# A change to a kernel

A Trainium2 kernel in Tile for eight cores. Each change is traced through the code before it is run; then its result is given, and at the end why.

## The inputs

From the reference program:

~~~python
kernel_name = 'mk_flamingo_gated_d1_seqx_r4_44239e'
~~~

The reference program's inputs, by name, type and shape, before any split over the cores:

~~~text
x: bfloat16 [16, 128, 256]
ctx_1024: bfloat16 [16, 128, 256]
g_xattn: bfloat16 [1]
g_ffn: bfloat16 [1]
L0_ffn_router_w: bfloat16 [256, 8]
L0_ffn_w1: bfloat16 [8, 256, 1024]
L0_ffn_b1: bfloat16 [8, 1024]
L0_ffn_w2: bfloat16 [8, 1024, 256]
L0_ffn_b2: bfloat16 [8, 256]
~~~

## The kernel

This version passes the check below.

~~~python
import numpy as np
import ml_dtypes
import concourse.bass as bass
import concourse.tile as tile
from concourse import libnrt, mybir
BF = mybir.dt.bfloat16
F32 = mybir.dt.float32
U32 = mybir.dt.uint32
I32 = mybir.dt.int32
ACTF = mybir.ActivationFunctionType
ALU = mybir.AluOpType
P = 128
D = 256
S = 128
NB = 2
E = 8
H = 1024
HC = 8
C = 128
BIG = 256.0
EPS = 1e-5
CORES = ("core_a", "core_b", "hbm")
def input_shard_spec():
    return {"x": (CORES, None, None), "ctx_1024": (CORES, None, None)}
def _tables():
    heads, hd = 16, 16
    half = hd // 2
    gam = 1.0 - np.exp(np.linspace(np.log(1.0 / 32.0), np.log(1.0 / 512.0), heads))
    base = (np.arange(0, hd, 2, dtype=np.float64) + 0.4 * hd) / (1.4 * hd)
    pos = np.arange(S, dtype=np.float64)
    scale = base[None, :] ** (pos / 512.0)[:, None]
    inv = 1.0 / 10000.0 ** (np.arange(half, dtype=np.float64) / half)
    ang = pos[:, None] * inv[None, :]
    sgn = np.tile(np.array([-1.0, 1.0]), half)
    dec = gam[None, :] ** (pos - 64.0)[:, None]
    out = []
    for down in (True, False):
        sc = 1.0 / scale if down else scale
        dc = 1.0 / dec if down else dec
        cos = np.repeat(np.cos(ang) * sc, 2, axis=-1)
        sin = np.repeat(np.sin(ang) * sc, 2, axis=-1) * sgn[None, :]
        out.append((dc[:, :, None] * cos[:, None, :]).reshape(S, D))
        out.append((dc[:, :, None] * sin[:, None, :]).reshape(S, D))
    return out
def _bf(a):
    return np.ascontiguousarray(a.astype(np.float32)).astype(ml_dtypes.bfloat16)
def _pack(cols):
    off, pos, parts = {}, 0, []
    for k, v in cols.items():
        off[k] = (pos, v.shape[1])
        parts.append(v)
        pos += v.shape[1]
        if pos % 2:
            parts.append(np.zeros((P, 1)))
            pos += 1
    return np.concatenate(parts, axis=1), off
def _consts():
    p = np.arange(P)
    ml = p % 64
    a = {}
    a["ident"] = np.eye(P)
    ev = ((p // 16) % 2 == 0).astype(np.float64)[:, None]
    a["even"] = np.concatenate([ev, 1.0 - ev], axis=1)
    a["causal"] = (ml[:, None] <= np.arange(64)[None, :]).astype(np.float64)
    a["bdiag"] = (p[:, None] // 16 == p[None, :] // 16).astype(np.float64)
    b = {}
    b["tri"] = (p[:, None] < p[None, :]).astype(np.float64) - BIG * np.eye(P)
    b["ones"] = np.ones((P, P))
    b["iotac"] = np.tile(np.arange(C, dtype=np.float64)[None, :], (P, 1)) - BIG
    b["iota8"] = np.tile(np.arange(E, dtype=np.float64)[None, :], (P, 1))
    return _pack(a), _pack(b)
def kernel(tc, ins, outs):
    nc = tc.nc
    (ca, offa), (cb, offb) = _consts()
    tabs = _tables()
    tk_dram = nc.inline_tensor(_bf(np.concatenate(tabs[0:2], axis=1)), name="rope_k")
    tq_dram = nc.inline_tensor(_bf(np.concatenate(tabs[2:4], axis=1)), name="rope_q")
    ca_dram = nc.inline_tensor(_bf(ca), name="const_a")
    cb_dram = nc.inline_tensor(_bf(cb), name="const_b")
    with tc.sbuf_pool(name="sb", bufs=1) as sb:
        fin = [sb.tile([P, D], BF, name=f"fin{b}") for b in range(NB)]
        with tc.manual_schedule():
            _compute(tc, sb, ins, fin, offa, offb, ca, cb, tk_dram, tq_dram, ca_dram, cb_dram)
        _gather(tc, sb, outs[0], fin)
def _gather(tc, sb, out, fin):
    nc = tc.nc
    every = [sb.tile([P, 8, D], BF, name=f"every{b}") for b in range(NB)]
    ov = out.rearrange("(r b) s d -> b s r d", r=8)
    with tc.collective(replica_groups=[list(range(8))], shared_outs=[every[0][:], every[1][:]], sems=4) as cc:
        for arm in tc.SwitchCoreId([mybir.EngineType.Pool, mybir.EngineType.SP], n=256):
            me = arm.logical % 8
            phys = [libnrt.logical_to_physical_core_id(arm.logical - me + r, arm.node_id_4, trn_type="TRN2") for r in range(8)]
            assert phys[me] == arm.pa.phys
            mask = [libnrt.get_dma_mask_from_physical(p, phys[0]) for p in phys]
            full = max(bin(m).count("1") for m in mask)
            far = [int(bin(m).count("1") < full) for m in mask]
            if me == 0:
                cc.wait_entry_barrier(synchronizes=[every[0][:], every[1][:]])
                for b in range(NB):
                    nc.sync.dma_start(out=ov[b, :, 0, :], in_=fin[b][:])
                for f in range(2):
                    for b in range(NB):
                        rs_ = [r for r in range(1, 8) if far[r] == f]
                        lo, hi = rs_[0], rs_[-1] + 1
                        assert rs_ == list(range(lo, hi))
                        cc.wait_inc(cc.sems[2 * f + b], sum(bin(mask[r]).count("1") for r in rs_), acquire=[every[b][:, lo:hi, :]])
                        nc.sync.dma_start(out=ov[b, :, lo:hi, :], in_=every[b][:, lo:hi, :])
            else:
                pa = libnrt.PhysicalAddress.from_phys(phys[0], node_id=arm.node_id_4)
                for b in range(NB):
                    cc.remote_dma(every[b][:, me, :], fin[b][:], remote_sem=cc.sems[2 * far[me] + b], pid=pa.pnc, routing_id=pa.rid,
                                  dma_engine_mask=mask[me])
def _compute(tc, sb, ins, fin, offa, offb, ca, cb, tk_dram, tq_dram, ca_dram, cb_dram):
    nc = tc.nc
    x, ctx = ins["x"], ins["ctx_1024"]
    xs = sb.tile([P, NB, D], BF, name="xs")
    nc.sync.dma_start(out=xs[:], in_=x.rearrange("b s d -> s b d"))
    tk = sb.tile([P, 2, D], BF, name="tk")
    nc.scalar.dma_start(out=tk[:], in_=tk_dram[:].rearrange("p (a d) -> p a d", a=2))
    gx = sb.tile([P, 2], BF, name="gx")
    nc.sync.dma_start(out=gx[:, 0:1], in_=ins["g_xattn"].rearrange("(o n) -> o n", o=1).to_broadcast([P, 1]))
    cx = sb.tile([P, NB, D], BF, name="cx")
    nc.scalar.dma_start(out=cx[:], in_=ctx.rearrange("b s d -> s b d"))
    cat = sb.tile([P, ca.shape[1]], BF, name="cat")
    nc.sync.dma_start(out=cat[:], in_=ca_dram[:])
    tq = sb.tile([P, 2, D], BF, name="tq")
    nc.scalar.dma_start(out=tq[:], in_=tq_dram[:].rearrange("p (a d) -> p a d", a=2))
    wr = sb.tile([P, 2, E], BF, name="wr")
    b1r = sb.tile([P, P], BF, name="b1r")
    cbt = sb.tile([P, cb.shape[1]], BF, name="cbt")
    b2 = sb.tile([E, D], BF, name="b2")
    nc.vector.memset(b1r[64:128, :], 0.0)
    nc.gpsimd.dma_start(out=wr[:], in_=ins["L0_ffn_router_w"].rearrange("(c p) e -> p c e", p=P))
    nc.gpsimd.dma_start(out=cbt[:], in_=cb_dram[:])
    nc.sync.dma_start(out=gx[:, 1:2], in_=ins["g_ffn"].rearrange("(o n) -> o n", o=1).to_broadcast([P, 1]))
    nc.gpsimd.dma_start(out=b1r[0:64, :], in_=ins["L0_ffn_b1"].rearrange("e (c p) -> (e c) p", p=P))
    nc.gpsimd.dma_start(out=b2[:], in_=ins["L0_ffn_b2"][:, :])
    w1, w2 = [], []
    for e in range(E):
        w1t = sb.tile([P, 2, H], BF, name=f"w1_{e}")
        nc.sync.dma_start(out=w1t[:], in_=ins["L0_ffn_w1"][e].rearrange("(c p) h -> p c h", p=P))
        w2t = sb.tile([P, HC, D], BF, name=f"w2_{e}")
        nc.sync.dma_start(out=w2t[:], in_=ins["L0_ffn_w2"][e].rearrange("(c p) d -> p c d", p=P))
        w1.append(w1t)
        w2.append(w2t)
    def cv(k):
        if k in offa:
            o, n = offa[k]
            return cat[:, o:o + n]
        o, n = offb[k]
        return cbt[:, o:o + n]
    nc.scalar.preload_act_table(ACTF.Gelu)
    dum = sb.tile([P, P], BF, name="dum")
    nc.vector.memset(dum[:], 0.0)
    mhalf = sb.tile([P, NB], F32, name="mhalf")
    nc.gpsimd.memset(mhalf[:], -0.5)
    hbuf, ybuf = [], []
    for t in range(2):
        hbuf.append(sb.tile([P, HC, C], BF, name=f"hT{t}"))
        ybuf.append(sb.tile([P, 2, C], BF, name=f"yT{t}"))
    def spin(bank, n, w=512):
        for _ in range(n):
            nc.tensor.matmul(bank[:, 0:w], lhsT=dum[:], rhs=dum[:, 0:1].to_broadcast([P, w]), start=True, stop=True, skip_group_check=True)
    tg = sb.tile([P, 2], F32, name="tg")
    nc.scalar.activation(tg[:, 0:1], gx[:, 0:1], ACTF.Tanh)
    bst = sb.tile([P, NB, 6], F32, name="bst")
    mv = sb.tile([P, NB, 2], F32, name="mv")
    rs = sb.tile([P, NB], F32, name="rs")
    ve = sb.tile([P, NB], F32, name="ve")
    rsg = sb.tile([P, NB], F32, name="rsg")
    for b in range(NB):
        nc.vector.bn_stats(bst[:, b, :], xs[:, b, :])
    for b in range(NB):
        nc.vector.bn_aggr(mv[:, b, :], bst[:, b, :])
    nc.vector.tensor_scalar(ve[:], mv[:, :, 1], EPS, None, ALU.add)
    nc.gpsimd.tensor_tensor(rs[:], ve[:], mhalf[:], ALU.pow)
    nc.gpsimd.tensor_tensor(rsg[:], rs[:], tg[:, 0:1].to_broadcast([P, NB]), ALU.mult)
    ev = sb.tile([P, 2], F32, name="ev")
    nc.gpsimd.tensor_copy(ev[:], cv("even"))
    def pairs(ap):
        return ap.rearrange("p (i two) -> p i two", two=2)
    def rope(pr, src, tab, b):
        nc.vector.tensor_tensor(pr[b][:, 0, :], src, tab[:, 0, :], ALU.mult)
        nc.vector.tensor_tensor(pairs(pr[b][:, 1, :]), pairs(src)[:, :, ::-1], pairs(tab[:, 1, :]), ALU.mult)
    kp = [sb.tile([P, 2, D], BF, name=f"kp{b}") for b in range(NB)]
    qp = [sb.tile([P, 2, D], BF, name=f"qp{b}") for b in range(NB)]
    xc = [sb.tile([P, D], BF, name=f"xc{b}") for b in range(NB)]
    for b in range(NB):
        rope(kp, cx[:, b, :], tk, b)
    for b in range(NB):
        nc.vector.tensor_scalar(xc[b][:], xs[:, b, :], mv[:, b, 0:1], rsg[:, b:b + 1], ALU.subtract, ALU.mult)
        rope(qp, xc[b][:], tq, b)
    kT = sb.tile([P, 4, P], BF, name="kT")
    qT = [sb.tile([P, 2, 2, P], BF, name=f"qT{b}") for b in range(NB)]
    sm = [sb.tile([P, 8, 64], BF, name=f"sm{r}") for r in range(4)]
    stt = sb.tile([P, 4, P], BF, name="stt")
    x1 = [sb.tile([P, D], BF, name=f"x1_{b}") for b in range(NB)]
    bst2 = sb.tile([P, NB, 6], F32, name="bst2")
    mv2 = sb.tile([P, NB, 2], F32, name="mv2")
    rs2 = sb.tile([P, NB], F32, name="rs2")
    ve2 = sb.tile([P, NB], F32, name="ve2")
    whl = sb.tile([P, 2, 2, E], BF, name="whl")
    with tc.psum_pool(name="psa", bufs=1) as psa:
        sps = [psa.tile([P, 8, 64], F32, name=f"sps{r}", tag="s", bufs=4) for r in range(4)]
        o = [psa.tile([P, D], F32, name=f"o{b}", tag=f"o{b}") for b in range(NB)]
        def tp(k, shape, nm, dt=F32):
            return psa.tile(shape, dt, name=nm, tag=f"tp{k}")
        def flat(r):
            return sps[r][:].rearrange("p a n -> p (a n)")
        def turn(dst, pr, c):
            cs = slice(c * P, (c + 1) * P)
            nc.tensor.matmul(dst, lhsT=pr[:, 0, cs], rhs=cv("ident"), start=True, stop=False)
            nc.tensor.matmul(dst, lhsT=pr[:, 1, cs], rhs=cv("ident"), start=False, stop=True)
        spin(flat(3), 8)
        tpk = tp(0, [P, 4, P], "tpk")
        for b in range(NB):
            for c in range(2):
                turn(tpk[:, 2 * b + c, :], kp[b], c)
        nc.scalar.copy(kT[:], tpk[:])
        st = tp(1, [P, 4, P], "st")
        for b in range(NB):
            for c in range(2):
                cs = slice(c * P, (c + 1) * P)
                nc.tensor.matmul(st[:, 2 * b + c, :], lhsT=kp[b][0:64, 0, cs], rhs=cx[0:64, b, cs], start=True, stop=False)
                nc.tensor.matmul(st[:, 2 * b + c, :], lhsT=kp[b][0:64, 1, cs], rhs=cx[0:64, b, cs], start=False, stop=True)
        nc.scalar.copy(stt[:], st[:])
        nc.gpsimd.tensor_tensor(stt[:], stt[:], cv("bdiag").unsqueeze(1).to_broadcast([P, 4, P]), ALU.mult)
        for b in range(NB):
            nc.tensor.matmul(o[b][:], lhsT=cv("ident"), rhs=xs[:, b, :], start=True, stop=False, skip_group_check=True)
        spin(flat(3), 3)
        tpq = [tp(b, [P, 2, P], f"tpq{b}") for b in range(NB)]
        for b in range(NB):
            for c in range(2):
                turn(tpq[b][:, c, :], qp[b], c)
        nc.scalar.activation(qT[0][:, :, 0, :], tpq[0][:], ACTF.Copy, scale=ev[:, 0:1])
        nc.vector.tensor_scalar(qT[1][:, :, 1, :], tpq[1][:], ev[:, 1:2], None, ALU.mult)
        nc.scalar.activation(qT[1][:, :, 0, :], tpq[1][:], ACTF.Copy, scale=ev[:, 0:1])
        nc.vector.tensor_scalar(qT[0][:, :, 1, :], tpq[0][:], ev[:, 1:2], None, ALU.mult)
        spin(flat(3), 5)
        for r in range(4):
            for bc in range(4):
                for blk in range(2):
                    nc.tensor.matmul(
                        sps[r][64 * blk:64 * blk + 64, 2 * bc:2 * bc + 2, :],
                        lhsT=kT[32 * r:32 * r + 32, bc, 64 * blk:64 * blk + 64],
                        rhs=qT[bc // 2][32 * r:32 * r + 32, bc % 2, :, 64 * blk:64 * blk + 64],
                        start=True, stop=True)
        for b in range(NB):
            for c in range(2):
                for par in range(2):
                    nc.tensor.matmul(o[b][64:128, c * P:(c + 1) * P], lhsT=qT[b][:, c, par, 64:128], rhs=stt[:, 2 * b + c, :],
                                     start=False, stop=False, skip_group_check=True)
        cau = cv("causal").unsqueeze(1).to_broadcast([P, 8, 64])
        for r in (1, 2):
            nc.scalar.copy(sm[r][:], sps[r][:])
        for r in (0, 3):
            nc.vector.tensor_tensor(sm[r][:], sps[r][:], cau, ALU.mult)
        nc.gpsimd.tensor_tensor(sm[1][:, 0:4, :], sm[1][:, 0:4, :], cau[:, 0:4, :], ALU.mult)
        nc.vector.tensor_tensor(sm[1][:, 4:8, :], sm[1][:, 4:8, :], cau[:, 4:8, :], ALU.mult)
        nc.vector.tensor_tensor(sm[2][:], sm[2][:], cau, ALU.mult)
        for t in range(2):
            nc.gpsimd.memset(ybuf[t][:], 0.0)
        nc.gpsimd.memset(hbuf[(E - 1) % 2][:], 0.0)
        def attend(rows):
            for r in rows:
                for b in range(NB):
                    for c in range(2):
                        for par in range(2):
                            h = c * 8 + r * 2 + par
                            for blk in range(2):
                                nc.tensor.matmul(
                                    o[b][64 * blk:64 * blk + 64, h * 16:h * 16 + 16],
                                    lhsT=sm[r][64 * blk:64 * blk + 64, 2 * (2 * b + c) + par, :],
                                    rhs=cx[64 * blk:64 * blk + 64, b, h * 16:h * 16 + 16],
                                    start=False, stop=True, skip_group_check=True)
        attend((0, 3))
        wm = tp(0, [P, E], "wm")
        for c in range(2):
            nc.tensor.matmul(wm[:], lhsT=cv("ones"), rhs=wr[:, c, :], start=(c == 0), stop=(c == 1))
        b1p = tp(1, [P, P], "b1p", BF)
        nc.tensor.transpose(b1p[:], b1r[:], cv("ident"))
        b1T = sb.tile([P, P], F32, name="b1T")
        wmm = sb.tile([P, E], F32, name="wmm")
        wcf = sb.tile([P, 2, E], F32, name="wcf")
        nc.scalar.copy(b1T[:], b1p[:])
        nc.scalar.activation(tg[:, 1:2], gx[:, 1:2], ACTF.Tanh)
        nc.scalar.activation(wmm[:], wm[:], ACTF.Copy, scale=1.0 / D)
        nc.gpsimd.tensor_tensor(wcf[:], wr[:], wmm[:].unsqueeze(1).to_broadcast([P, 2, E]), ALU.subtract)
        nc.gpsimd.tensor_copy(whl[:, 0, :, :], wcf[:])
        nc.gpsimd.tensor_tensor(whl[:, 1, :, :], wcf[:], whl[:, 0, :, :], ALU.subtract)
        attend((1, 2))
        for b in range(NB):
            nc.scalar.copy(x1[b][:], o[b][:])
        for b in range(NB):
            nc.vector.bn_stats(bst2[:, b, :], o[b][:])
        spin(flat(0), 1)
        for b in range(NB):
            nc.vector.bn_aggr(mv2[:, b, :], bst2[:, b, :])
        nc.vector.tensor_scalar(ve2[:], mv2[:, :, 1], EPS, None, ALU.add)
        nc.gpsimd.tensor_tensor(rs2[:], ve2[:], mhalf[:], ALU.pow)
        xn = [sb.tile([P, D], BF, name=f"xn{b}") for b in range(NB)]
        xtp = [tp(b, [P, 2, P], f"xtp{b}", BF) for b in range(NB)]
        x1T = [sb.tile([P, 2, P], BF, name=f"x1T{b}") for b in range(NB)]
        for b in range(NB):
            for c in range(2):
                nc.tensor.transpose(xtp[b][:, c, :], x1[b][:, c * P:(c + 1) * P], cv("ident"))
            nc.scalar.copy(x1T[b][:], xtp[b][:])
        spin(flat(0), 1)
        lg = tp(0, [P, NB, E], "lg")
        for b in range(NB):
            k = 0
            for c in range(2):
                for hl in range(2):
                    nc.tensor.matmul(lg[:, b, :], lhsT=x1T[b][:, c, :], rhs=whl[:, hl, c, :], start=(k == 0), stop=(k == 3))
                    k += 1
        ops = [psa.tile([P, D], F32, name=f"ops{b}", tag=f"o{b}") for b in range(NB)]
        for b in range(NB):
            nc.tensor.matmul(ops[b][:], lhsT=cv("ident"), rhs=x1[b][:], start=True, stop=False, skip_group_check=True)
        spin(flat(0), 2)
        m8 = sb.tile([P, NB, 8], F32, name="m8")
        i8 = sb.tile([P, NB, 8], U32, name="i8")
        for b in range(NB):
            nc.vector.max(m8[:, b, :], lg[:, b, :])
        for b in range(NB):
            nc.vector.max_index(i8[:, b, :], m8[:, b, :], lg[:, b, :])
        s12 = sb.tile([P, NB, 2, E], BF, name="s12")
        nc.vector.tensor_tensor(s12[:], cv("iota8").unsqueeze(1).unsqueeze(1).to_broadcast([P, NB, 2, E]),
                                i8[:, :, 0:2].unsqueeze(3).to_broadcast([P, NB, 2, E]), ALU.is_equal)
        rk = tp(1, [P, NB, E], "rk")
        for k in range(2):
            nc.tensor.matmul(rk[:, 0, :], lhsT=cv("tri"), rhs=s12[:, 0, k, :], start=(k == 0), stop=(k == 1))
        for k in range(2):
            nc.tensor.matmul(rk[:, 1, :], lhsT=cv("ones"), rhs=s12[:, 0, k, :], start=(k == 0), stop=False)
        for k in range(2):
            nc.tensor.matmul(rk[:, 1, :], lhsT=cv("tri"), rhs=s12[:, 1, k, :], start=False, stop=(k == 1))
        ct = psa.tile([1, E], F32, name="ct", tag="s", bufs=4)
        for k in range(4):
            nc.tensor.matmul(ct[:], lhsT=cv("ones")[:, 0:1], rhs=s12[:, k // 2, k % 2, :], start=(k == 0), stop=(k == 3))
        rkm = sb.tile([P, NB, E], BF, name="rkm")
        spin(flat(0), 2)
        for b in range(NB):
            nc.vector.tensor_scalar(xn[b][:], x1[b][:], mv2[:, b, 0:1], rs2[:, b:b + 1], ALU.subtract, ALU.mult)
        nc.vector.tensor_copy(rkm[:], rk[:])
        dl = sb.tile([P, NB], F32, name="dl")
        nc.gpsimd.tensor_tensor(dl[:], m8[:, :, 0], m8[:, :, 1], ALU.subtract)
        nc.gpsimd.tensor_tensor(dl[:], dl[:], rs2[:], ALU.mult)
        th = sb.tile([P, NB], F32, name="th")
        nc.scalar.activation(th[:], dl[:], ACTF.Tanh, scale=0.5)
        wt = sb.tile([P, NB, 2], F32, name="wt")
        nc.gpsimd.tensor_scalar(wt[:, :, 0], th[:], 0.5, 0.5, ALU.mult, ALU.add)
        nc.gpsimd.tensor_scalar(wt[:, :, 1], th[:], -0.5, 0.5, ALU.mult, ALU.add)
        nc.gpsimd.tensor_scalar(wt[:], wt[:], tg[:, 1:2], None, ALU.mult)
        d12 = sb.tile([P, NB, 2, E], F32, name="d12")
        nc.gpsimd.tensor_tensor(d12[:], s12[:], wt[:].unsqueeze(3).to_broadcast([P, NB, 2, E]), ALU.mult)
        gt = sb.tile([P, NB, E], BF, name="gt")
        nc.gpsimd.tensor_tensor(gt[:], d12[:, :, 0, :], d12[:, :, 1, :], ALU.add)
        n_reg, k_reg = {}, {}
        for eng in (nc.tensor, nc.scalar, nc.vector):
            k_reg[eng] = {v: eng.alloc_register(f"k{v}") for v in (1, 2, 4, P)}
            for v, r in k_reg[eng].items():
                eng.reg_mov(r, v)
            n_reg[eng] = [eng.alloc_register(f"n{e}") for e in range(E)]
        def shapes(eng, e, want):
            k, n = k_reg[eng], n_reg[eng][e]
            regs = [eng.shape_register(len(want) * e + i) for i in range(len(want))]
            one = (k[1], k[1])
            pats = []
            for w in want:
                if w == "row":
                    pats.append([(k[1], n), one, one, one])
                elif w == "same":
                    pats.append([(0, n), one, one, one])
                else:
                    pats.append([(k[1], n), (k[P], k[w]), one, one])
            eng.move_shape(regs, pats)
            return regs
        pes, xds, pts, gsl, hTs, yTs, ytp, yss = ([None] * E for _ in range(8))
        reg_pe, reg_act, reg_dve = ([None] * E for _ in range(3))
        def sel(e):
            pes[e] = sb.tile([P, NB, C], BF, name="pe", bufs=4)
            nc.vector.tensor_tensor(pes[e][:], cv("iotac").unsqueeze(1).to_broadcast([P, NB, C]),
                                    rkm[:, :, e:e + 1].to_broadcast([P, NB, C]), ALU.is_equal)
        def disp(e):
            xd = tp(0, [P, 2, C], "xd")
            xds[e] = sb.tile([P, 2, C], BF, name="xds", bufs=2)
            for c in range(2):
                for b in range(NB):
                    dst, src = xd[:, c, :], pes[e][:, b, :]
                    if e:
                        dst, src = dst.shape_from_register(reg_pe[e][0]), src.shape_from_register(reg_pe[e][0])
                    nc.tensor.matmul(dst, lhsT=xn[b][:, c * P:(c + 1) * P], rhs=src, start=(b == 0), stop=(b == 1))
            dst, src = xds[e][:], xd[:]
            if e:
                dst, src = dst.shape_from_register(reg_act[e][1]), src.shape_from_register(reg_act[e][1])
            nc.scalar.activation(dst, src, ACTF.Copy)
        def turn_sel(e):
            pg = tp(1, [P, NB * P // 2 + 4], "pg")
            ptp, gs = pg[:, 0:P].bitcast(BF), pg[:, P:P + 1]
            for b in range(NB):
                nc.tensor.transpose(ptp[:, b * P:(b + 1) * P], pes[e][:, b, :], cv("ident"))
            for b in range(NB):
                nc.tensor.matmul(gs, lhsT=pes[e][:, b, :], rhs=gt[:, b, e:e + 1], start=(b == 0), stop=(b == 1))
            gsl[e] = sb.tile([P, 1], F32, name="gsl", bufs=3)
            nc.vector.tensor_copy(gsl[e][:], gs)
            pts[e] = sb.tile([P, NB * P], BF, name="pts", bufs=3)
            nc.vector.tensor_copy(pts[e][:], ptp)
        def mm1(e):
            row, same = reg_pe[e]
            hTs[e] = hbuf[e % 2]
            for half in range(2):
                hp = psa.tile([P, 4, C], F32, name="hp", tag="s", bufs=4)
                by_act = e < E - 1
                for q in range(4):
                    hc = half * 4 + q
                    i = e * HC + hc
                    dst = hp[:, q, :].shape_from_register(row)
                    if not by_act:
                        nc.tensor.matmul(dst, lhsT=b1r[:], rhs=cv("ident")[:, i:i + 1].to_broadcast([P, C]).shape_from_register(same), start=True, stop=False)
                    for c in range(2):
                        nc.tensor.matmul(dst, lhsT=w1[e][:, c, hc * P:(hc + 1) * P], rhs=xds[e][:, c, :].shape_from_register(row), start=(by_act and c == 0), stop=(c == 1))
                if by_act:
                    for q in range(4):
                        nc.scalar.activation(hTs[e][:, half * 4 + q, :].shape_from_register(reg_act[e][2]), hp[:, q, :].shape_from_register(reg_act[e][2]), ACTF.Gelu, bias=b1T[:, e * HC + half * 4 + q:e * HC + half * 4 + q + 1])
                    continue
                nc.scalar.activation(hTs[e][:, half * 4:half * 4 + 4, :].shape_from_register(reg_act[e][0]), hp[:].shape_from_register(reg_act[e][0]), ACTF.Gelu)
        def mm2(e):
            row = reg_pe[e][0]
            y = psa.tile([P, 2, C], F32, name="y", tag="s", bufs=4)
            for c in range(2):
                for hc in range(HC):
                    nc.tensor.matmul(y[:, c, :].shape_from_register(row), lhsT=w2[e][:, hc, c * P:(c + 1) * P], rhs=hTs[e][:, hc, :].shape_from_register(row),
                                     start=(hc == 0), stop=(hc == HC - 1))
            yTs[e] = ybuf[e % 2]
            nc.vector.tensor_copy(yTs[e][:].shape_from_register(reg_dve[e][0]), y[:].shape_from_register(reg_dve[e][0]))
        def mm2_last(e):
            yss[e] = sb.tile([P, D], BF, name="ys", bufs=2)
            for c in range(2):
                cs = slice(c * P, (c + 1) * P)
                y = psa.tile([P, P], F32, name="yl", tag="s", bufs=4)
                for hc in range(HC):
                    nc.tensor.matmul(y[:], lhsT=hTs[e][:, hc, :], rhs=w2[e][:, hc, cs], start=(hc == 0), stop=(hc == HC - 1))
                nc.vector.tensor_scalar(yss[e][:, cs], y[:], gsl[e][:], None, ALU.mult)
        def turn_y(e):
            ytp = psa.tile([P, D], BF, name="ytp", tag="s", bufs=4)
            for c in range(2):
                nc.tensor.transpose(ytp[:, c * P:(c + 1) * P], yTs[e][:, c, :], cv("ident"))
            yss[e] = sb.tile([P, D], BF, name="ys", bufs=2)
            nc.vector.tensor_scalar(yss[e][:], ytp[:], gsl[e][:], None, ALU.mult)
        def comb(e):
            for b in range(NB):
                nc.tensor.matmul(ops[b][:], lhsT=pts[e][:, b * P:(b + 1) * P], rhs=yss[e][:], start=False, stop=(e == E - 1), skip_group_check=True)
        def regs(e):
            reg_pe[e] = shapes(nc.tensor, e, ("row", "same"))
            reg_act[e] = shapes(nc.scalar, e, (4, 2, "row"))
            reg_dve[e] = shapes(nc.vector, e, (2,))
        sel(0)
        cni = sb.tile([1, E], I32, name="cni")
        nc.vector.tensor_scalar(cni[:], ct[:], 1.0, float(C), ALU.max, ALU.min)
        disp(0)
        for eng in (nc.tensor, nc.scalar, nc.vector):
            eng.load(n_reg[eng], cni[0:1, :])
        sel(1)
        regs(0)
        for e in range(E + 2):
            if e + 1 < E:
                regs(e + 1)
                disp(e + 1)
            if e + 2 < E:
                sel(e + 2)
            if e < E:
                mm1(e)
            if 2 <= e <= E:
                turn_y(e - 2)
            if e < E:
                turn_sel(e)
            if 1 <= e < E:
                mm2(e - 1)
            elif e == E:
                mm2_last(e - 1)
            if e >= 2:
                comb(e - 2)
            if e == 2:
                gtp = tp(1, [E, NB * P], "gtp", BF)
                for b in range(NB):
                    nc.tensor.transpose(gtp[:, b * P:(b + 1) * P], gt[:, b, :], cv("ident"))
                gT = sb.tile([E, NB * P], BF, name="gT")
                nc.scalar.copy(gT[:], gtp[:])
            if e == 3:
                for b in range(NB):
                    nc.tensor.matmul(ops[b][:], lhsT=gT[:, b * P:(b + 1) * P], rhs=b2[:], start=False, stop=False, skip_group_check=True)
        nc.scalar.copy(fin[0][:], ops[0][:])
        nc.vector.tensor_copy(fin[1][:], ops[1][:])
~~~

## The check

Each version is built for the chip and then run in the instruction-level simulator with its race detector on. The run must end, and the outputs must be finite and agree with the reference within bounds. A version can fail by a data race, a semaphore race, a deadlock, NaN or inf, wrong values, a read of memory that it has not written, or a refusal by the build. The simulator fills memory that was never written with NaN and refuses most reads of bytes that still belong to an earlier tile. Tile gives a tile its slot at its first write; tiles of one tag take their slots in the order in which the code first writes them, while other ready work may be reordered; a deadlock over slots is found when the kernel is built. The race detector takes semaphore waits and drains, with what follows from them, as order. Queue order serves between TensorE's matmuls and transposes, except in the row-tile case below; on another engine it does not order a compute instruction's write after an earlier compute instruction's read, whatever the distance. It also counts as data races, when nothing orders them, two engines on one PSUM bank and 32-partition quadrant, reads included; two matmuls from different row tiles of one tiling mode into one bank and quadrant; and two Pool instructions in which different Q7 cores both read or both write the same 16 partitions, the cores being counted from each operand's start partition. A wait on an engine's compute instruction covers its earlier compute instructions. Most reads of SBUF or PSUM bytes last written under another tensor's name are refused, padding included.

## Change 1, to the kernel above

~~~diff
--- before.py
+++ after.py
@@ -74,13 +74,13 @@
     (ca, offa), (cb, offb) = _consts()
     tabs = _tables()
     tk_dram = nc.inline_tensor(_bf(np.concatenate(tabs[0:2], axis=1)), name="rope_k")
-    tq_dram = nc.inline_tensor(_bf(np.concatenate(tabs[2:4], axis=1)), name="rope_q")
+    ca = np.concatenate([ca] + tabs[2:4], axis=1)
     ca_dram = nc.inline_tensor(_bf(ca), name="const_a")
     cb_dram = nc.inline_tensor(_bf(cb), name="const_b")
     with tc.sbuf_pool(name="sb", bufs=1) as sb:
         fin = [sb.tile([P, D], BF, name=f"fin{b}") for b in range(NB)]
         with tc.manual_schedule():
-            _compute(tc, sb, ins, fin, offa, offb, ca, cb, tk_dram, tq_dram, ca_dram, cb_dram)
+            _compute(tc, sb, ins, fin, offa, offb, ca, cb, tk_dram, ca_dram, cb_dram)
         _gather(tc, sb, outs[0], fin)
 def _gather(tc, sb, out, fin):
     nc = tc.nc
@@ -110,7 +110,7 @@
                 for b in range(NB):
                     cc.remote_dma(every[b][:, me, :], fin[b][:], remote_sem=cc.sems[2 * far[me] + b], pid=pa.pnc, routing_id=pa.rid,
                                   dma_engine_mask=mask[me])
-def _compute(tc, sb, ins, fin, offa, offb, ca, cb, tk_dram, tq_dram, ca_dram, cb_dram):
+def _compute(tc, sb, ins, fin, offa, offb, ca, cb, tk_dram, ca_dram, cb_dram):
     nc = tc.nc
     x, ctx = ins["x"], ins["ctx_1024"]
     xs = sb.tile([P, NB, D], BF, name="xs")
@@ -118,13 +118,12 @@
     tk = sb.tile([P, 2, D], BF, name="tk")
     nc.scalar.dma_start(out=tk[:], in_=tk_dram[:].rearrange("p (a d) -> p a d", a=2))
     gx = sb.tile([P, 2], BF, name="gx")
-    nc.sync.dma_start(out=gx[:, 0:1], in_=ins["g_xattn"].rearrange("(o n) -> o n", o=1).to_broadcast([P, 1]))
     cx = sb.tile([P, NB, D], BF, name="cx")
-    nc.scalar.dma_start(out=cx[:], in_=ctx.rearrange("b s d -> s b d"))
+    nc.sync.dma_start(out=cx[:], in_=ctx.rearrange("b s d -> s b d"))
+    nc.scalar.dma_start(out=gx[:, 0:1], in_=ins["g_xattn"].rearrange("(o n) -> o n", o=1).to_broadcast([P, 1]))
     cat = sb.tile([P, ca.shape[1]], BF, name="cat")
+    tq = cat[:, ca.shape[1] - 2 * D:].rearrange("p (a d) -> p a d", a=2)
     nc.sync.dma_start(out=cat[:], in_=ca_dram[:])
-    tq = sb.tile([P, 2, D], BF, name="tq")
-    nc.scalar.dma_start(out=tq[:], in_=tq_dram[:].rearrange("p (a d) -> p a d", a=2))
     wr = sb.tile([P, 2, E], BF, name="wr")
     b1r = sb.tile([P, P], BF, name="b1r")
     cbt = sb.tile([P, cb.shape[1]], BF, name="cbt")
@@ -132,17 +131,21 @@
     nc.vector.memset(b1r[64:128, :], 0.0)
     nc.gpsimd.dma_start(out=wr[:], in_=ins["L0_ffn_router_w"].rearrange("(c p) e -> p c e", p=P))
     nc.gpsimd.dma_start(out=cbt[:], in_=cb_dram[:])
-    nc.sync.dma_start(out=gx[:, 1:2], in_=ins["g_ffn"].rearrange("(o n) -> o n", o=1).to_broadcast([P, 1]))
+    nc.scalar.dma_start(out=gx[:, 1:2], in_=ins["g_ffn"].rearrange("(o n) -> o n", o=1).to_broadcast([P, 1]))
     nc.gpsimd.dma_start(out=b1r[0:64, :], in_=ins["L0_ffn_b1"].rearrange("e (c p) -> (e c) p", p=P))
-    nc.gpsimd.dma_start(out=b2[:], in_=ins["L0_ffn_b2"][:, :])
-    w1, w2 = [], []
-    for e in range(E):
-        w1t = sb.tile([P, 2, H], BF, name=f"w1_{e}")
-        nc.sync.dma_start(out=w1t[:], in_=ins["L0_ffn_w1"][e].rearrange("(c p) h -> p c h", p=P))
-        w2t = sb.tile([P, HC, D], BF, name=f"w2_{e}")
-        nc.sync.dma_start(out=w2t[:], in_=ins["L0_ffn_w2"][e].rearrange("(c p) d -> p c d", p=P))
-        w1.append(w1t)
-        w2.append(w2t)
+    w1 = [sb.tile([P, 2, H], BF, name=f"w1_{e}") for e in range(E)]
+    w2 = [sb.tile([P, HC, D], BF, name=f"w2_{e}") for e in range(E)]
+    def load1(e):
+        nc.sync.dma_start(out=w1[e][:], in_=ins["L0_ffn_w1"][e].rearrange("(c p) h -> p c h", p=P))
+    def load2(e, parts=1):
+        n = HC // parts
+        for i in range(parts):
+            nc.sync.dma_start(out=w2[e][:, i * n:(i + 1) * n, :], in_=ins["L0_ffn_w2"][e].rearrange("(c p) d -> p c d", p=P)[:, i * n:(i + 1) * n, :])
+    load1(0)
+    for e in range(1, E):
+        load1(e)
+        load2(e - 1)
+    load2(E - 1, 4)
     def cv(k):
         if k in offa:
             o, n = offa[k]
@@ -153,7 +156,7 @@
     dum = sb.tile([P, P], BF, name="dum")
     nc.vector.memset(dum[:], 0.0)
     mhalf = sb.tile([P, NB], F32, name="mhalf")
-    nc.gpsimd.memset(mhalf[:], -0.5)
+    nc.vector.memset(mhalf[:], -0.5)
     hbuf, ybuf = [], []
     for t in range(2):
         hbuf.append(sb.tile([P, HC, C], BF, name=f"hT{t}"))
@@ -175,6 +178,7 @@
     nc.vector.tensor_scalar(ve[:], mv[:, :, 1], EPS, None, ALU.add)
     nc.gpsimd.tensor_tensor(rs[:], ve[:], mhalf[:], ALU.pow)
     nc.gpsimd.tensor_tensor(rsg[:], rs[:], tg[:, 0:1].to_broadcast([P, NB]), ALU.mult)
+    nc.gpsimd.dma_start(out=b2[:], in_=ins["L0_ffn_b2"][:, :])
     ev = sb.tile([P, 2], F32, name="ev")
     nc.gpsimd.tensor_copy(ev[:], cv("even"))
     def pairs(ap):
@@ -189,10 +193,11 @@
         rope(kp, cx[:, b, :], tk, b)
     for b in range(NB):
         nc.vector.tensor_scalar(xc[b][:], xs[:, b, :], mv[:, b, 0:1], rsg[:, b:b + 1], ALU.subtract, ALU.mult)
+    for b in range(NB):
         rope(qp, xc[b][:], tq, b)
     kT = sb.tile([P, 4, P], BF, name="kT")
     qT = [sb.tile([P, 2, 2, P], BF, name=f"qT{b}") for b in range(NB)]
-    sm = [sb.tile([P, 8, 64], BF, name=f"sm{r}") for r in range(4)]
+    sm = [[sb.tile([P, 8, 64], BF, name=f"sm{b}{c}") for c in range(2)] for b in range(NB)]
     stt = sb.tile([P, 4, P], BF, name="stt")
     x1 = [sb.tile([P, D], BF, name=f"x1_{b}") for b in range(NB)]
     bst2 = sb.tile([P, NB, 6], F32, name="bst2")
@@ -201,12 +206,12 @@
     ve2 = sb.tile([P, NB], F32, name="ve2")
     whl = sb.tile([P, 2, 2, E], BF, name="whl")
     with tc.psum_pool(name="psa", bufs=1) as psa:
-        sps = [psa.tile([P, 8, 64], F32, name=f"sps{r}", tag="s", bufs=4) for r in range(4)]
+        sps = [[psa.tile([P, 8, 64], F32, name=f"sps{b}{c}", tag="s", bufs=4) for c in range(2)] for b in range(NB)]
         o = [psa.tile([P, D], F32, name=f"o{b}", tag=f"o{b}") for b in range(NB)]
         def tp(k, shape, nm, dt=F32):
             return psa.tile(shape, dt, name=nm, tag=f"tp{k}")
         def flat(r):
-            return sps[r][:].rearrange("p a n -> p (a n)")
+            return sps[r // 2][r % 2][:].rearrange("p a n -> p (a n)")
         def turn(dst, pr, c):
             cs = slice(c * P, (c + 1) * P)
             nc.tensor.matmul(dst, lhsT=pr[:, 0, cs], rhs=cv("ident"), start=True, stop=False)
@@ -232,48 +237,40 @@
         for b in range(NB):
             for c in range(2):
                 turn(tpq[b][:, c, :], qp[b], c)
-        nc.scalar.activation(qT[0][:, :, 0, :], tpq[0][:], ACTF.Copy, scale=ev[:, 0:1])
-        nc.vector.tensor_scalar(qT[1][:, :, 1, :], tpq[1][:], ev[:, 1:2], None, ALU.mult)
-        nc.scalar.activation(qT[1][:, :, 0, :], tpq[1][:], ACTF.Copy, scale=ev[:, 0:1])
-        nc.vector.tensor_scalar(qT[0][:, :, 1, :], tpq[0][:], ev[:, 1:2], None, ALU.mult)
-        spin(flat(3), 5)
-        for r in range(4):
-            for bc in range(4):
+        for par in range(2):
+            nc.scalar.activation(qT[0][:, :, par, :], tpq[0][:], ACTF.Copy, scale=ev[:, par:par + 1])
+            nc.vector.tensor_scalar(qT[1][:, :, par, :], tpq[1][:], ev[:, par:par + 1], None, ALU.mult)
+        spin(flat(3), 3)
+        for b in range(NB):
+            for c in range(2):
                 for blk in range(2):
-                    nc.tensor.matmul(
-                        sps[r][64 * blk:64 * blk + 64, 2 * bc:2 * bc + 2, :],
-                        lhsT=kT[32 * r:32 * r + 32, bc, 64 * blk:64 * blk + 64],
-                        rhs=qT[bc // 2][32 * r:32 * r + 32, bc % 2, :, 64 * blk:64 * blk + 64],
-                        start=True, stop=True)
-        for b in range(NB):
+                    for r in range(4):
+                        nc.tensor.matmul(
+                            sps[b][c][64 * blk:64 * blk + 64, 2 * r:2 * r + 2, :],
+                            lhsT=kT[32 * r:32 * r + 32, 2 * b + c, 64 * blk:64 * blk + 64],
+                            rhs=qT[b][32 * r:32 * r + 32, c, :, 64 * blk:64 * blk + 64],
+                            start=True, stop=True)
             for c in range(2):
                 for par in range(2):
                     nc.tensor.matmul(o[b][64:128, c * P:(c + 1) * P], lhsT=qT[b][:, c, par, 64:128], rhs=stt[:, 2 * b + c, :],
                                      start=False, stop=False, skip_group_check=True)
         cau = cv("causal").unsqueeze(1).to_broadcast([P, 8, 64])
-        for r in (1, 2):
-            nc.scalar.copy(sm[r][:], sps[r][:])
-        for r in (0, 3):
-            nc.vector.tensor_tensor(sm[r][:], sps[r][:], cau, ALU.mult)
-        nc.gpsimd.tensor_tensor(sm[1][:, 0:4, :], sm[1][:, 0:4, :], cau[:, 0:4, :], ALU.mult)
-        nc.vector.tensor_tensor(sm[1][:, 4:8, :], sm[1][:, 4:8, :], cau[:, 4:8, :], ALU.mult)
-        nc.vector.tensor_tensor(sm[2][:], sm[2][:], cau, ALU.mult)
-        for t in range(2):
-            nc.gpsimd.memset(ybuf[t][:], 0.0)
-        nc.gpsimd.memset(hbuf[(E - 1) % 2][:], 0.0)
-        def attend(rows):
-            for r in rows:
-                for b in range(NB):
-                    for c in range(2):
-                        for par in range(2):
-                            h = c * 8 + r * 2 + par
-                            for blk in range(2):
-                                nc.tensor.matmul(
-                                    o[b][64 * blk:64 * blk + 64, h * 16:h * 16 + 16],
-                                    lhsT=sm[r][64 * blk:64 * blk + 64, 2 * (2 * b + c) + par, :],
-                                    rhs=cx[64 * blk:64 * blk + 64, b, h * 16:h * 16 + 16],
-                                    start=False, stop=True, skip_group_check=True)
-        attend((0, 3))
+        for b in range(NB):
+            nc.scalar.copy(sm[b][1][:], sps[b][1][:])
+        nc.vector.tensor_tensor(sm[0][0][:], sps[0][0][:], cau, ALU.mult)
+        nc.gpsimd.tensor_tensor(sm[0][1][:, 0:4, :], sm[0][1][:, 0:4, :], cau[:, 0:4, :], ALU.mult)
+        nc.vector.tensor_tensor(sm[0][1][:, 4:8, :], sm[0][1][:, 4:8, :], cau[:, 4:8, :], ALU.mult)
+        nc.vector.tensor_tensor(sm[1][0][:], sps[1][0][:], cau, ALU.mult)
+        nc.vector.tensor_tensor(sm[1][1][:], sm[1][1][:], cau, ALU.mult)
+        def attend(b, c):
+            for g in (4, 5, 6, 7, 0, 1, 2, 3):
+                h = c * 8 + g
+                for blk in range(2):
+                    nc.tensor.matmul(
+                        o[b][64 * blk:64 * blk + 64, h * 16:h * 16 + 16],
+                        lhsT=sm[b][c][64 * blk:64 * blk + 64, g, :],
+                        rhs=cx[64 * blk:64 * blk + 64, b, h * 16:h * 16 + 16],
+                        start=False, stop=True, skip_group_check=True)
         wm = tp(0, [P, E], "wm")
         for c in range(2):
             nc.tensor.matmul(wm[:], lhsT=cv("ones"), rhs=wr[:, c, :], start=(c == 0), stop=(c == 1))
@@ -288,24 +285,32 @@
         nc.gpsimd.tensor_tensor(wcf[:], wr[:], wmm[:].unsqueeze(1).to_broadcast([P, 2, E]), ALU.subtract)
         nc.gpsimd.tensor_copy(whl[:, 0, :, :], wcf[:])
         nc.gpsimd.tensor_tensor(whl[:, 1, :, :], wcf[:], whl[:, 0, :, :], ALU.subtract)
-        attend((1, 2))
-        for b in range(NB):
-            nc.scalar.copy(x1[b][:], o[b][:])
-        for b in range(NB):
-            nc.vector.bn_stats(bst2[:, b, :], o[b][:])
+        xtp, x1T = [None] * NB, [None] * NB
+        attend(0, 0)
+        attend(0, 1)
+        nc.scalar.copy(x1[0][:], o[0][:])
+        attend(1, 0)
+        nc.vector.bn_stats(bst2[:, 0, :], x1[0][:])
+        def turn_x1(b):
+            xtp[b] = tp(b, [P, 2, P], f"xtp{b}", BF)
+            x1T[b] = sb.tile([P, 2, P], BF, name=f"x1T{b}")
+            for c in range(2):
+                nc.tensor.transpose(xtp[b][:, c, :], x1[b][:, c * P:(c + 1) * P], cv("ident"))
+            nc.scalar.copy(x1T[b][:], xtp[b][:])
+        attend(1, 1)
+        turn_x1(0)
+        nc.scalar.copy(x1[1][:], o[1][:])
+        nc.vector.bn_aggr(mv2[:, 0, :], bst2[:, 0, :])
+        nc.vector.bn_stats(bst2[:, 1, :], x1[1][:])
         spin(flat(0), 1)
-        for b in range(NB):
-            nc.vector.bn_aggr(mv2[:, b, :], bst2[:, b, :])
+        turn_x1(1)
+        spin(flat(0), 1)
+        nc.vector.bn_aggr(mv2[:, 1, :], bst2[:, 1, :])
         nc.vector.tensor_scalar(ve2[:], mv2[:, :, 1], EPS, None, ALU.add)
+        ngm = sb.tile([P, 1], F32, name="ngm")
+        nc.gpsimd.tensor_scalar(ngm[:], mv2[:, 1, 0:1], -1.0, None, ALU.mult)
         nc.gpsimd.tensor_tensor(rs2[:], ve2[:], mhalf[:], ALU.pow)
         xn = [sb.tile([P, D], BF, name=f"xn{b}") for b in range(NB)]
-        xtp = [tp(b, [P, 2, P], f"xtp{b}", BF) for b in range(NB)]
-        x1T = [sb.tile([P, 2, P], BF, name=f"x1T{b}") for b in range(NB)]
-        for b in range(NB):
-            for c in range(2):
-                nc.tensor.transpose(xtp[b][:, c, :], x1[b][:, c * P:(c + 1) * P], cv("ident"))
-            nc.scalar.copy(x1T[b][:], xtp[b][:])
-        spin(flat(0), 1)
         lg = tp(0, [P, NB, E], "lg")
         for b in range(NB):
             k = 0
@@ -338,8 +343,10 @@
             nc.tensor.matmul(ct[:], lhsT=cv("ones")[:, 0:1], rhs=s12[:, k // 2, k % 2, :], start=(k == 0), stop=(k == 3))
         rkm = sb.tile([P, NB, E], BF, name="rkm")
         spin(flat(0), 2)
-        for b in range(NB):
-            nc.vector.tensor_scalar(xn[b][:], x1[b][:], mv2[:, b, 0:1], rs2[:, b:b + 1], ALU.subtract, ALU.mult)
+        nmr = sb.tile([P, 1], F32, name="nmr")
+        nc.gpsimd.tensor_tensor(nmr[:], ngm[:], rs2[:, 1:2], ALU.mult)
+        nc.vector.tensor_scalar(xn[0][:], x1[0][:], mv2[:, 0, 0:1], rs2[:, 0:1], ALU.subtract, ALU.mult)
+        nc.scalar.activation(xn[1][:], x1[1][:], ACTF.Identity, bias=nmr[:], scale=rs2[:, 1:2])
         nc.vector.tensor_copy(rkm[:], rk[:])
         dl = sb.tile([P, NB], F32, name="dl")
         nc.gpsimd.tensor_tensor(dl[:], m8[:, :, 0], m8[:, :, 1], ALU.subtract)
@@ -434,12 +441,12 @@
             nc.vector.tensor_copy(yTs[e][:].shape_from_register(reg_dve[e][0]), y[:].shape_from_register(reg_dve[e][0]))
         def mm2_last(e):
             yss[e] = sb.tile([P, D], BF, name="ys", bufs=2)
-            for c in range(2):
-                cs = slice(c * P, (c + 1) * P)
-                y = psa.tile([P, P], F32, name="yl", tag="s", bufs=4)
-                for hc in range(HC):
-                    nc.tensor.matmul(y[:], lhsT=hTs[e][:, hc, :], rhs=w2[e][:, hc, cs], start=(hc == 0), stop=(hc == HC - 1))
-                nc.vector.tensor_scalar(yss[e][:, cs], y[:], gsl[e][:], None, ALU.mult)
+            y = [psa.tile([P, P], F32, name=f"yl{c}", tag="s", bufs=4) for c in range(2)]
+            for hc in range(HC):
+                for c in range(2):
+                    nc.tensor.matmul(y[c][:], lhsT=hTs[e][:, hc, :], rhs=w2[e][:, hc, c * P:(c + 1) * P], start=(hc == 0), stop=(hc == HC - 1))
+            for c in range(2):
+                nc.vector.tensor_scalar(yss[e][:, c * P:(c + 1) * P], y[c][:], gsl[e][:], None, ALU.mult)
         def turn_y(e):
             ytp = psa.tile([P, D], BF, name="ytp", tag="s", bufs=4)
             for c in range(2):
~~~

### Trace

1. Hunks in the diff's order.
- `kernel`: `tq_dram` goes; `ca` gains the two query rope tables as its last 512 columns.
- `_compute` signature: `tq_dram` leaves the parameters.
- First loads: `cx` moves to the sync queue and `gx[:, 0:1]` to the scalar queue; `tq` becomes a view of `cat`.
- Weights: `gx[:, 1:2]` moves to scalar; `w1`/`w2` are loaded by `load1`/`load2`, with `w2[7]` in four parts.
- `mhalf` memset moves from Pool to Vector; the `b2` load moves after the `rsg` op.
- The rope loop is split in two.
- `sm` and `sps` are indexed by `[b][c]` instead of `r`; `flat` follows (tag `s`, 4 bufs).
- Scores, causal mask and `attend` are reordered; the memsets of `ybuf` and `hbuf[1]` are removed.
- `x1`, statistics and transposes are interleaved per `b`; `ngm` is new.
- `xn[1]` moves to the Scalar engine, with new `nmr`.
- `mm2_last` uses two `yl` tiles with `hc` as the outer loop.

2. Packed constants. `_pack` gives ident 128, even 2, causal 64, bdiag 128, all even, so 322 columns. `offa` is formed before the concatenation, so its offsets stand. The new width is 834, and `cat[:, ca.shape[1] - 2 * D:]` starts at 834 - 512 = 322. The byte offset is 644, legal for bf16. `tabs[2:4]` are [128, 256] each, giving `[P, 2, 256]`. The view holds the former tables, written under the name `cat`.

3. Loads. `load1(0)`, then for e = 1..7 `load1(e)` and `load2(e - 1)`, then `load2(7, 4)`. Is any `w2` missed? The loop covers 0..6, and the tail has n = 8/4 = 2 with chunks 0:2, 2:4, 4:6, 6:8, all eight. `gx` columns 0 and 1 are each written once before their Tanh reads. `b2` is first read at e = 3, long after its load in the code. All weight bytes have a writer.

4. `mhalf` is written by Vector and read by Pool in `nc.gpsimd.tensor_tensor(rs[:], ve[:], mhalf[:], ALU.pow)`. That is a cross-engine read-after-write on a tile, for which a semaphore is generated from tracked accesses. It closes there.

5. PSUM banks of the scores. Before, `sps[r]` gave each row group r its own 2 KiB bank: 8 × 64 fp32 = 2048 bytes. Now `sps[b][c]` is one such bank and the inner loop is `for r in range(4):`, writing `sps[b][c][64 * blk:64 * blk + 64, 2 * r:2 * r + 2, :]` from `lhsT=kT[32 * r:32 * r + 32, 2 * b + c, ...]`. First trips, b = 0, c = 0, blk = 0:
- r = 0: K rows 0..31, row tile 0; output partitions 0..63, columns 0..127 of bank `sps00`.
- r = 1: K rows 32..63, row tile 32; output partitions 0..63, columns 128..255 of the same bank.
- r = 2 and r = 3: row tiles 64 and 96; columns 256..383 and 384..511; same bank, same quadrants 0 and 1.
A middle trip, b = 1, c = 0, blk = 1, sends row tiles 0, 32, 64, 96 into bank `sps10`, quadrants 2 and 3. The last, b = 1, c = 1, blk = 1, does the same in `sps11`.

6. Do disjoint columns or queue order save this? The Trainium skill's page on PSUM says different row tiles may not access one bank at the same time, that software must keep them apart, and that such writes in one tiling mode to one bank and quadrant raise the collision error or give wrong sums. All four have the same tile form, K = 32 with 64 output columns, so they are one tiling mode. The columns differ, but the hazard goes by bank and quadrant. Queue order is stated to serve between TensorE instructions except across row tiles. Both are TensorE instructions, for which Tile leaves only queue order in one tensor, and no instruction of another engine stands between r = 0 and r = 1. Nothing orders the pair.

7. In the old order, consecutive blocks of one r stayed in one row tile per bank, so that separation was the protection and it is gone. The finding does not depend on timing or data: the detector counts the unordered pair.

8. `attend`. K rows `64 * blk` go to output partitions `64 * blk`: row tile 0 writes quadrants 0, 1 and row tile 64 writes quadrants 2, 3 of `o[b]`. Different quadrants, so no clash.

9. Removed memsets. Who now writes `ybuf[0]` beyond the count? `mm2` copies through `shape_from_register(reg_dve[e][0])`, only n columns in each half. `turn_y(0)`, at e = 2, transposes `yTs[e][:, c, :]`, all 128 columns. With 256 tokens and two choices among 8 experts the mean count is 64, so columns past n were never written. `mm2_last` likewise reads all of `hTs[7][:, hc, :]`. No added line clears either buffer. `pts` zeros do not cancel NaN in `comb`. This is a second fault, met later in the program.

10. Mask and per-b part. `sm[b][1]` is copied by Scalar and then multiplied, with `sm[0][1]` split 0:4 on Pool and 4:8 on Vector; Pool touches only SBUF. `sm[1][1]` is multiplied in place on Vector. The head index is `g = 2r + par`, so `h = c * 8 + g` agrees with the old `c * 8 + r * 2 + par`. `bn_stats` now reads `x1` in SBUF, bf16 rather than the fp32 sums; a rounding change only. While Scalar reads `o[0]`, `attend(1, 0)` writes `o[1]`, another bank.

11. `xn[1]` = Identity(x1 · rs2 + nmr) with nmr = -mean · rs2: the same algebra. `ngm` and `nmr` are [P, 1] fp32, written on Pool before use, with tracked dependencies. `mm2_last` holds two `yl` banks beside an `ytp`, three of the four `s` slots at most there, and each `yl` has its own accumulation group per bank. No fault shows.

12. Weighing. Two faults stand. The unwritten columns of `ybuf` would be read from e = 2 of the expert loop. The score matmuls clash in the attention phase, well before, in every trip and on every schedule. The earlier and certain one decides: the forecast is a data race in PSUM from different row tiles writing one bank and quadrant.

Verdict before the run: it fails with a data race (chance of passing: 3 in 100).

### Result

The version failed with a data race.

~~~text
concourse.bass_interp.WorkerRaceCondition: Worker process crashed during simulation: 1 (exit code 1), 2 (exit code 1), 3 (exit code 1), 4 (exit code 1), 5 (exit code 1), 6 (exit code 1), 7 (exit code 1), 8 (exit code 1)
Worker 1 raised bass_rust.PsumBankConflict: PSUM bank conflict (core 0): PE WRITE(sps00_215) and the earlier PE WRITE(sps00_215) both use PSUM bank 3, partitions 0-31, and nothing orders them: the earlier instruction is PE instruction #82 and engine PE is only synchronized with PE instructions through #66. PSUM collision: two Tensor Engine matmuls from different row tiles (stationary operands at SBUF partitions 0 and 32, tiling mode 32x64) write the same PSUM bank quadrant (partitions 0-63 and 0-63) without ordering. The PE array runs different row tiles of one tiling mode concurrently; on trn [cut]
Prior Instruction I-272 :  PE Matmult wait:S[Activation_88]>=5 out=[dt.float32@sps00_215_set:[[512, 64], [1, 128]]] in=[dt.bfloat16@qT0_198_set:[[512, 32], [128, 2], [1, 64]], dt.bfloat16@kT_197_set:[[512, 32], [1, 64]]] start_tensor_calc=True stop_tensor_calc=True tile_size=(32, 64) tile_position=(0, 0) ldweights=False  layer=timed_kernel
Current Instruction I-273 :  PE Matmult out=[dt.float32@sps00_215_set+128:[[512, 64], [1, 128]]] in=[dt.bfloat16@qT0_198_set+16384:[[512, 32], [128, 2], [1, 64]], dt.bfloat16@kT_197_set+16384:[[512, 32], [1, 64]]] start_tensor_calc=True stop_tensor_calc=True tile_size=(32, 64) tile_position=(32, 0) ldweights=False  layer=timed_kernel
Prior Instruction Traceback:
File "kernel.py", line 83, in kernel
_compute(tc, sb, ins, fin, offa, offb, ca, cb, tk_dram, ca_dram, cb_dram)
File "kernel.py", line 248, in _compute
nc.tensor.matmul(
~~~

## Trying a fix

Step 5 found it: the message's I-272 and I-273 are its r = 0 and r = 1 in `sps00`, row tiles 0 and 32, bank 3. One bank per r is restored, keeping the per-b loops. Step 9's lost memsets return too.

~~~diff
--- before.py
+++ after.py
@@ -198,5 +198,5 @@
     kT = sb.tile([P, 4, P], BF, name="kT")
     qT = [sb.tile([P, 2, 2, P], BF, name=f"qT{b}") for b in range(NB)]
-    sm = [[sb.tile([P, 8, 64], BF, name=f"sm{b}{c}") for c in range(2)] for b in range(NB)]
+    sm = [sb.tile([P, 8, 64], BF, name=f"sm{r}") for r in range(4)]
     stt = sb.tile([P, 4, P], BF, name="stt")
     x1 = [sb.tile([P, D], BF, name=f"x1_{b}") for b in range(NB)]
@@ -207,10 +207,10 @@
     whl = sb.tile([P, 2, 2, E], BF, name="whl")
     with tc.psum_pool(name="psa", bufs=1) as psa:
-        sps = [[psa.tile([P, 8, 64], F32, name=f"sps{b}{c}", tag="s", bufs=4) for c in range(2)] for b in range(NB)]
+        sps = [psa.tile([P, 8, 64], F32, name=f"sps{r}", tag="s", bufs=4) for r in range(4)]
         o = [psa.tile([P, D], F32, name=f"o{b}", tag=f"o{b}") for b in range(NB)]
         def tp(k, shape, nm, dt=F32):
             return psa.tile(shape, dt, name=nm, tag=f"tp{k}")
         def flat(r):
-            return sps[r // 2][r % 2][:].rearrange("p a n -> p (a n)")
+            return sps[r][:].rearrange("p a n -> p (a n)")
         def turn(dst, pr, c):
             cs = slice(c * P, (c + 1) * P)
@@ -247,5 +247,5 @@
                     for r in range(4):
                         nc.tensor.matmul(
-                            sps[b][c][64 * blk:64 * blk + 64, 2 * r:2 * r + 2, :],
+                            sps[r][64 * blk:64 * blk + 64, 4 * b + 2 * c:4 * b + 2 * c + 2, :],
                             lhsT=kT[32 * r:32 * r + 32, 2 * b + c, 64 * blk:64 * blk + 64],
                             rhs=qT[b][32 * r:32 * r + 32, c, :, 64 * blk:64 * blk + 64],
@@ -256,11 +256,14 @@
                                      start=False, stop=False, skip_group_check=True)
         cau = cv("causal").unsqueeze(1).to_broadcast([P, 8, 64])
-        for b in range(NB):
-            nc.scalar.copy(sm[b][1][:], sps[b][1][:])
-        nc.vector.tensor_tensor(sm[0][0][:], sps[0][0][:], cau, ALU.mult)
-        nc.gpsimd.tensor_tensor(sm[0][1][:, 0:4, :], sm[0][1][:, 0:4, :], cau[:, 0:4, :], ALU.mult)
-        nc.vector.tensor_tensor(sm[0][1][:, 4:8, :], sm[0][1][:, 4:8, :], cau[:, 4:8, :], ALU.mult)
-        nc.vector.tensor_tensor(sm[1][0][:], sps[1][0][:], cau, ALU.mult)
-        nc.vector.tensor_tensor(sm[1][1][:], sm[1][1][:], cau, ALU.mult)
+        for r in (1, 2):
+            nc.scalar.copy(sm[r][:], sps[r][:])
+        for r in (0, 3):
+            nc.vector.tensor_tensor(sm[r][:], sps[r][:], cau, ALU.mult)
+        nc.gpsimd.tensor_tensor(sm[1][:, 0:4, :], sm[1][:, 0:4, :], cau[:, 0:4, :], ALU.mult)
+        nc.vector.tensor_tensor(sm[1][:, 4:8, :], sm[1][:, 4:8, :], cau[:, 4:8, :], ALU.mult)
+        nc.vector.tensor_tensor(sm[2][:], sm[2][:], cau, ALU.mult)
+        for t in range(2):
+            nc.gpsimd.memset(ybuf[t][:], 0.0)
+        nc.gpsimd.memset(hbuf[(E - 1) % 2][:], 0.0)
         def attend(b, c):
             for g in (4, 5, 6, 7, 0, 1, 2, 3):
@@ -269,5 +272,5 @@
                     nc.tensor.matmul(
                         o[b][64 * blk:64 * blk + 64, h * 16:h * 16 + 16],
-                        lhsT=sm[b][c][64 * blk:64 * blk + 64, g, :],
+                        lhsT=sm[g // 2][64 * blk:64 * blk + 64, 2 * (2 * b + c) + g % 2, :],
                         rhs=cx[64 * blk:64 * blk + 64, b, h * 16:h * 16 + 16],
                         start=False, stop=True, skip_group_check=True)
~~~

Each score bank now receives scores only from row tile 32 * r, in 16 disjoint pieces: four (b, c), two blk, two parities. `attend` reads the same head through r = g // 2, parity g % 2. The four `s` slots are as before. The memsets cover the columns beyond the count that `turn_y` and `mm2_last` read. What remains uncertain is the untested later code: the per-b statistics, the Identity step for `xn[1]` and the moved loads. These traced clean, so passing is likely. Chance of passing: 86 in 100.

The patched version passed the check.

The pass confirms that one bank per r removes the race; the patched version was not run on a chip. The patch cures the fault and adds no wait between matmuls. It gives up the masks per (b, c): `attend(0, 0)` now needs all four `sm[r]`, so the scores of both b. The returned memsets were never tested alone, so their need rests on step 9; they could also stand where `hbuf` and `ybuf` are made.

## Why change 1 failed

The rule comes from the message and the Trainium skill's PSUM page: different row tiles of one tiling mode may not write one bank and quadrant unordered, and neither separate columns nor queue order serves there. Before the change, `sps[r]` gave each row group its own bank.

A chip would be harmed: the PSUM page measured error 1004 at 4 or more fp32 columns per matmul, and each matmul here writes 128.

The trace in hindsight. Steps 5 and 6 decided it, and step 7's protection, one bank per r, is what the patched version has again. The counts of step 2 hold: 128 + 2 + 64 + 128 = 322 columns, 834 in all. Step 9's second fault, the removed memsets, was not run to: the race stopped the first run, and the patched version has the memsets back, so no run shows what their absence does. The passing run bears out the packed tables, the loads, the statistics and transposes per b, `xn[1]` on the Scalar engine and the two `yl` tiles. It says nothing of step 10's masks on `sm[b][c]`, which the patch replaced.

To carry over. When a loop over row groups of the stationary operand is regrouped, check that matmuls from different row tiles of one tiling mode do not come to meet unordered in one PSUM bank and quadrant; separate columns and queue order do not protect them.
